# A change to a kernel

A Trainium2 kernel in raw Bass. Each change is traced through the code before it is run; then its result is given, and at the end why.

## The inputs

From the reference program:

~~~python
kernel_name = 'mk_adj_preln_d1_adj_r2_39692c'
_drawn_inputs = setup_inputs
def setup_inputs(seed: int=0):
    np.random.seed(seed)
    _w = jnp.asarray
    def _rec_inputs():
        import jax
        import jax.numpy as jnp
        _gk = jax.random.key(seed)
        x = -0.001547 + 1.001 * jax.random.normal(jax.random.fold_in(_gk, 1), (64, 128, 128), jnp.float32)
        _w = (1.0 + jnp.arange(128, dtype=jnp.float32)) ** (-0.5)
        _w = _w / _w.mean()
        _pij = jnp.clip(0.125 * _w[:, None] * _w[None, :], 0.0, 1.0)
        _a = jax.random.uniform(jax.random.fold_in(_gk, 2), (64, 128, 128)) < _pij
        _a = jnp.logical_or(_a, jnp.swapaxes(_a, -1, -2))
        _a = jnp.logical_or(_a, jnp.eye(128, dtype=bool))
        _af = _a.astype(jnp.float32)
        _af = _af * jax.random.uniform(jax.random.fold_in(_gk, 3), (64, 128, 128), jnp.float32, 0.05, 4.99997)
        adj = _af
        return (x, adj)
    x, adj = _rec_inputs()
    def _L0_gnn_setup():
        import jax, jax.numpy as jnp
        import numpy as np
        B, N, NAB, NF, NG = (8, 128, 128, 128, 64)
        CUTOFF = 5.0
        LN2 = float(np.log(2.0))
        def ssp(x):
            return jax.nn.softplus(x) - LN2
        key = jax.random.key(seed)
        ks = jax.random.split(key, 12)
        r = jax.random.normal(ks[0], (B, N, NAB), dtype=jnp.float32)
        e = jax.random.uniform(ks[1], (B, N, N), dtype=jnp.float32) * CUTOFF
        A = (jax.random.uniform(ks[2], (B, N, N)) < 0.3).astype(jnp.float32)
        s = 0.05
        W1 = jax.random.normal(ks[3], (NF, NG), dtype=jnp.float32) * s
        b1 = jnp.zeros((NF,), jnp.float32)
        W2 = jax.random.normal(ks[4], (NF, NF), dtype=jnp.float32) * s
        b2 = jnp.zeros((NF,), jnp.float32)
        Wa = jax.random.normal(ks[5], (NF, NAB), dtype=jnp.float32) * s
        Wd1 = jax.random.normal(ks[6], (NAB, NF), dtype=jnp.float32) * s
        bd1 = jnp.zeros((NAB,), jnp.float32)
        Wd2 = jax.random.normal(ks[7], (NAB, NAB), dtype=jnp.float32) * s
        bd2 = jnp.zeros((NAB,), jnp.float32)
        return {'r': r, 'e': e, 'A': A, 'W1': W1, 'b1': b1, 'W2': W2, 'b2': b2, 'Wa': Wa, 'Wd1': Wd1, 'bd1': bd1, 'Wd2': Wd2, 'bd2': bd2}
    _L0_gnn_all = _L0_gnn_setup()
    _L0_gnn_in = {k: v for k, v in _L0_gnn_all.items() if k in ('W1', 'b1', 'W2', 'b2', 'Wa', 'Wd1', 'bd1', 'Wd2', 'bd2')}
    del _L0_gnn_all
    return {'x': x, 'adj': adj, 'L0_gnn_W1': _L0_gnn_in['W1'], 'L0_gnn_b1': _L0_gnn_in['b1'], 'L0_gnn_W2': _L0_gnn_in['W2'], 'L0_gnn_b2': _L0_gnn_in['b2'], 'L0_gnn_Wa': _L0_gnn_in['Wa'], 'L0_gnn_Wd1': _L0_gnn_in['Wd1'], 'L0_gnn_bd1': _L0_gnn_in['bd1'], 'L0_gnn_Wd2': _L0_gnn_in['Wd2'], 'L0_gnn_bd2': _L0_gnn_in['bd2']}
def setup_inputs(seed=0):
    import zlib
    import numpy as np
    out = dict(_drawn_inputs(seed))
    spreads = {'L0_gnn_b1': (0.0, 0.1),
     'L0_gnn_b2': (0.0, 0.1),
     'L0_gnn_bd1': (0.0, 0.346),
     'L0_gnn_bd2': (0.0, 0.1)}
    factors = {}
    for name, (base, spread) in spreads.items():
        noise = np.random.default_rng([zlib.crc32(name.encode()), seed]).standard_normal(out[name].shape)
        drawn = base * np.exp(spread * noise) if base else spread * noise
        out[name] = jnp.asarray(drawn.astype(out[name].dtype))
    for name, factor in factors.items():
        out[name] = (out[name] * factor).astype(out[name].dtype)
    return out
~~~

## The kernel

This version passes the check below. Lines that stand in the diff are not repeated here, as marked.

~~~python
import numpy as np
import concourse.bass as bass
from concourse import mybir
# ... lines 4 to 18 stand in the diff
COEFF = float(np.float32(-0.5) / (WIDTH * WIDTH))
LN2 = 0.6931471805599453
# ... lines 21 to 34 stand in the diff
    fp32 = mybir.dt.float32
# ... lines 36 to 41 stand in the diff
            return ctx.enter_context(nc.sbuf_tensor(name, shape, dt))
        def ps(name, shape):
            return ctx.enter_context(nc.psum_tensor(name, shape, fp32))
        def sem(name):
            return ctx.enter_context(nc.semaphore(name))
        weights_sb = sb("weights_sb", [P, sum(COLUMNS.values())])
        def columns_of(name):
            names = list(COLUMNS)
            first = sum(COLUMNS[other] for other in names[:names.index(name)])
            return weights_sb[:, first:first + COLUMNS[name]]
        offs_col = columns_of("neg_offsets")
        b1_col, bd1_col = columns_of("b1"), columns_of("bd1")
        w1_nat = columns_of("w1")
        w1_sb = columns_of("w1_t")
        ident = columns_of("identity")
# ... lines 57 to 62 stand in the diff
        z_bound = sb("z_bound", [P, 2])
        z_most = sb("z_most", [1, 1])
# ... lines 65 to 98 stand in the diff
        own_step = sem("own_step")
# ... lines 100 to 215 stand in the diff
                dve.drain()
                nc.vector.bn_aggr(mean_var[:, :], stats[:, :]).then_inc(mean_done, 1)
                dve.wait_ge(mean_done, b + 1)
                nc.vector.tensor_scalar(var_eps[:, :], mean_var[:, 1:2], EPS, None, ALU.add).then_inc(var_ready, 1)
            def normalise(b):
# ... lines 221 to 238 stand in the diff
            def softplus_hidden(turn):
# ... lines 240 to 286 stand in the diff
                instruction.then_inc(own_step, 1)
                dve.wait_ge(own_step, steps[0])
            dve.wait_ge(batch_in, LOADS)
            norm_stats(0)
            dve.wait_ge(weights_in, WEIGHTS)
            own(nc.vector.scalar_tensor_tensor(out=w1_abs[:, :], in0=w1_nat[:, :], scalar=-1.0, in1=w1_nat[:, :],
                                               op0=ALU.mult, op1=ALU.max))
            own(nc.vector.scalar_tensor_tensor(out=z_bound[:, 1:2], in0=b1_col[:, :], scalar=-1.0, in1=b1_col[:, :],
                                               op0=ALU.mult, op1=ALU.max))
            own(nc.vector.tensor_reduce(z_bound[:, 0:1], w1_abs[:, :], AX, ALU.add))
            nc.vector.tensor_tensor(z_bound[:, 0:1], z_bound[:, 0:1], z_bound[:, 1:2], ALU.add).then_inc(bound_ready, 1)
            own(nc.vector.tensor_scalar(b1_shift[:, :], b1_col[:, :], -LN2, None, ALU.add))
            dve.wait_ge(bound_row, 1)
# ... lines 300 to 348 stand in the diff
            def ln_hidden(turn):
# ... lines 350 to 491 stand in the diff
    from concourse.bass_utils import run_bass_kernel_spmd
    distances = adj.reshape(B, GROUPS, QUARTERS, QT, 2, N).transpose(0, 2, 4, 3, 1, 5).reshape(B, QUARTERS, 2, QT, HALF)
    parts = {
        "neg_offsets": np.tile(-OFFSETS, 2).reshape(P, 1), "b1": L0_gnn_b1.reshape(P, 1), "bd1": L0_gnn_bd1.reshape(P, 1),
        "w1": L0_gnn_W1, "w1_t": np.tile(L0_gnn_W1.T, (2, 1)), "identity": np.eye(P, dtype=np.float32),
        "wa_t": L0_gnn_Wa.T, "w2_t": L0_gnn_W2.T, "wd1_t": L0_gnn_Wd1.T, "wd2_t": L0_gnn_Wd2.T,
        "b2": np.tile(L0_gnn_b2, (P, 1)), "bd2": np.tile(L0_gnn_bd2, (P, 1)),
    }
    arrays = {
        "x_t": x.transpose(1, 0, 2), "adj_t": adj.transpose(2, 0, 1), "distances": distances,
        "weights": np.concatenate([parts[name] for name in COLUMNS], axis=1),
    }
    arrays = {k: np.ascontiguousarray(v) for k, v in arrays.items()}
    nc = bacc.Bacc("TRN2", target_bir_lowering=False, num_devices=1)
    args = [nc.dram_tensor(k, v.shape, mybir.dt.from_np(v.dtype), kind="ExternalInput").ap() for k, v in arrays.items()]
    out_t = nc.dram_tensor("out_t", (P, B, F), mybir.dt.float32, kind="ExternalOutput").ap()
    gnn_kernel(nc, *args, out_t)
    got = run_bass_kernel_spmd(nc, [arrays], core_ids=[0]).results[0]["out_t"]
    return np.ascontiguousarray(got.transpose(1, 0, 2))
~~~

## The check

Each version is built for the chip and then run in the instruction-level simulator with its race detector on. The run must end, and the outputs must be finite and agree with the reference within bounds. A version can fail by a data race, a semaphore race, a deadlock, NaN or inf, wrong values, a read of memory that it has not written, or a refusal by the build. The simulator fills memory that was never written with NaN and refuses most reads of bytes that still belong to an earlier tile.

## Change 1, to the kernel above

~~~diff
--- before.py
+++ after.py
@@ -4,15 +4,16 @@
 from contextlib import ExitStack
 B, N, F, M = 64, 128, 128, 64
 P = 128
-ROWS_PER_TILE = 8
-TILES = N // ROWS_PER_TILE
 GROUPS = 4
 ROWS = N // GROUPS
 HALF = GROUPS * N
 QUARTERS = 4
-QT = TILES // QUARTERS
-SPLIT = 2
+QT = 4
+TILES = QUARTERS * QT
 PAIRS = TILES // 2
+CHUNKS = 4
+RING = 4
+R_RING = 4
 CUTOFF = 5.0
 OFFSETS = np.arange(M, dtype=np.float32) * np.float32(CUTOFF / (M - 1))
 WIDTH = OFFSETS[1] - OFFSETS[0]
@@ -21,14 +22,10 @@
 EXP_CEILING = 2.0 ** 60
 SAFE_Z = 40.0
 EPS = 1e-5
-SLOT_Y, SLOT_HIDDEN, SLOT_X, SLOT_RF, SLOT_OUT = 2, 4, 10, 12, 14
-SLOTS = [SLOT_Y, SLOT_HIDDEN, SLOT_X, SLOT_RF, SLOT_OUT]
-STEP_STATS, STEP_NORM = 5, 7
-STEP_LOADED = STEP_STATS
-QUARTER_STEPS = [6, 8, 12, 15]
-STEP_EXP, STEP_CEILING, STEP_LN, STEP_SOFTPLUS = 5, 7, 9, 11
-DIAG_STEP = ROWS + 1
-FIRST_SLOTS = 2
+SLOT_FIRST, SLOT_SECOND = 2, 5
+STEP_STATS, STEP_NORM, STEP_SQUARE_A = 0, 1, 1
+STEP_EXP, STEP_CEILING, STEP_LN, STEP_SOFTPLUS = 3, 3, 4, 4
+SLOTS = 4
 COLUMNS = {"neg_offsets": 1, "b1": 1, "bd1": 1, "w1": M, "w1_t": F, "identity": P, "wa_t": F, "w2_t": F,
            "wd1_t": F, "wd2_t": F, "b2": F, "bd2": F}
 def gnn_kernel(nc, x_t, adj_t, distances, weights, out_t):
@@ -36,6 +33,7 @@
     ALU = mybir.AluOpType
     ACT = mybir.ActivationFunctionType
     AX = mybir.AxisListType.X
+    squares = nc.dram_tensor("squares", (B, QUARTERS, 2, QT, HALF), fp32, kind="Internal").ap()
     ctx = ExitStack()
     with ctx:
         def sb(name, shape, dt=fp32):
@@ -57,6 +55,7 @@
         wa_sb, w2_sb = columns_of("wa_t"), columns_of("w2_t")
         wd1_sb, wd2_sb = columns_of("wd1_t"), columns_of("wd2_t")
         b2_all, bd2_all = columns_of("b2"), columns_of("bd2")
+        b2_col = sb("b2_col", [P, 1])
         w1_abs = sb("w1_abs", [P, M])
         b1_shift = sb("b1_shift", [P, 1])
         power_col = sb("power_col", [P, 1])
@@ -65,34 +64,38 @@
         z_safe = sb("z_safe", [1, 1], mybir.dt.int32)
         x_sb = sb("x_sb", [P, 2, F])
         adj_sb = sb("adj_sb", [P, 2, N])
-        diag = sb("diag", [P, N * DIAG_STEP])
+        adj_sq = sb("adj_sq", [P, N])
         stats = sb("stats", [P, 6])
         mean_var = sb("mean_var", [P, 2])
         var_eps = sb("var_eps", [P, 1])
         rstd = sb("rstd", [P, 1])
         xn = sb("xn", [P, F])
         xnt = sb("xnt", [P, N])
-        rf = sb("rf", [P, 2, F])
-        rf_b2 = sb("rf_b2", [P, F])
+        rft_next = sb("rft_next", [P, N])
+        rft = sb("rft", [P, N])
+        zeros = sb("zeros", [P, N])
         x_bd2 = sb("x_bd2", [P, 4, F])
-        y_sb = sb("y_sb", [P, F])
+        y_now = sb("y_now", [P, N])
         yt = sb("yt", [P, N])
         zd = sb("zd", [P, N])
         soft_d = sb("soft_d", [P, N])
         hd = sb("hd", [P, N])
         out_sb = sb("out_sb", [P, F])
-        dist_wide = sb("dist_wide", [P, QUARTERS, QT, HALF])
+        dist_wide = sb("dist_wide", [P, RING, 2, HALF])
+        sq_wide = sb("sq_wide", [P, RING, 2, 2, HALF])
         sq = sb("sq", [P, 2, 2, HALF])
-        gauss = sb("gauss", [P, 4, HALF])
-        soft = sb("soft", [P, 2, 2 * HALF])
-        h = sb("h", [P, 2, 2 * HALF])
-        msg = sb("msg", [P, 4, 2, HALF])
-        z_ps = ps("z_ps", [P, 2, 2 * HALF])
-        slot_ps = ps("slot_ps", [P, P])
-        filt_ps = ps("filt_ps", [P, 2, HALF])
-        y_ps = ps("y_ps", [P, HALF])
+        gauss = sb("gauss", [P, 2, 2, HALF])
+        soft = sb("soft", [P, CHUNKS * HALF])
+        h = sb("h", [P, 2, CHUNKS, HALF])
+        factor = sb("factor", [P, R_RING, 2, HALF])
+        product = sb("product", [P, CHUNKS, HALF])
+        z_ps = ps("z_ps", [P, CHUNKS, HALF])
+        filt_ps = ps("filt_ps", [P, CHUNKS, HALF])
+        z_all = z_ps[:, :, :].rearrange("p c e -> p (c e)")
+        slot_a, slot_b = z_ps[:, CHUNKS - 1, 0:P], z_ps[:, CHUNKS - 1, P:2 * P]
         first_ps = filt_ps[:, 0, 0:P]
         bound_ps = filt_ps[0:1, 1, 0:P]
+        b2_ps = filt_ps[:, 2, 0:P]
         weights_in = sem("weights_in")
         batch_in = sem("batch_in")
         cleared = sem("cleared")
@@ -100,116 +103,163 @@
         bound_ready = sem("bound_ready")
         bound_row = sem("bound_row")
         flag_set = sem("flag_set")
-        diag_zeroed = sem("diag_zeroed")
-        diag_set = sem("diag_set")
-        wide_in = [sem(f"wide_in_{k}") for k in range(QUARTERS)]
+        adj_squared = sem("adj_squared")
+        squares_stored = sem("squares_stored")
+        dist_in = [sem(f"dist_in_{k}") for k in range(RING)]
+        sq_in = [sem(f"sq_in_{k}") for k in range(RING)]
         sq_done = sem("sq_done")
         gauss_done = sem("gauss_done")
         z_ready = sem("z_ready")
+        z_taken = sem("z_taken")
         exp_done = sem("exp_done")
         clamp_done = sem("clamp_done")
         ln_done = sem("ln_done")
         h_done = sem("h_done")
-        filt_ready = sem("filt_ready")
-        msg_done = sem("msg_done")
-        summed = sem("summed")
-        y_done = sem("y_done")
+        half_a = sem("half_a")
+        half_b = sem("half_b")
+        filt_a = sem("filt_a")
+        filt_b = sem("filt_b")
+        filt_taken = sem("filt_taken")
+        factor_done = sem("factor_done")
+        y_ready = sem("y_ready")
+        rft_set = sem("rft_set")
         slot_ready = sem("slot_ready")
         slot_done = sem("slot_done")
         mean_done = sem("mean_done")
         var_ready = sem("var_ready")
         rstd_done = sem("rstd_done")
         xn_done = sem("xn_done")
-        rf_b2_done = sem("rf_b2_done")
         soft_d_exp = sem("soft_d_exp")
         soft_d_cut = sem("soft_d_cut")
         soft_d_ln = sem("soft_d_ln")
         hd_done = sem("hd_done")
         out_written = sem("out_written")
-        FILT_CREDIT, MSG_CREDIT, Y_CREDIT, OUT_CREDIT = 2, 8, 1, 32
-        def slot_count(b, slot):
-            return FIRST_SLOTS + len(SLOTS) * b + SLOTS.index(slot) + 1
+        A_CREDIT, B_CREDIT, TAKEN_CREDIT, Y_CREDIT, OUT_CREDIT = 2, 6, 16, 1, 32
+        FIRST_SLOTS = 3
+        LOADS = 16 * 2
+        WEIGHTS = 16
+        def slots_before(b):
+            return FIRST_SLOTS + SLOTS * b
+        def loads_of(b, p):
+            return 16 * ((PAIRS // RING) * b + p // RING + 1)
         block = ctx.enter_context(nc.Block())
-        LOADS = 16 * 2
         @block.sync
         def _(sp):
             def load(b, buf):
                 sp.dma_start(x_sb[:, buf, :], x_t[:, b, :]).then_inc(batch_in, 16)
-                sp.dma_start(adj_sb[:, buf, :], adj_t[:, b, :]).then_inc(batch_in, 16)
-            def load_wide(k, source):
-                for u in range(2):
-                    sp.dma_start(dist_wide[u * M:(u + 1) * M, k, :, :],
-                                 distances[source, k, u, :, :].partition_broadcast(M)).then_inc(wide_in[k], 16)
-            def batch(b, following, stores):
-                for k in range(QUARTERS):
-                    sp.wait_ge(sq_done, PAIRS * b + QT // 2 * (k + 1))
-                    load_wide(k, b + 1)
-                    if k == 1:
-                        sp.wait_ge(diag_set, QUARTERS * (b + 1) + 1)
+                flat = distances[b, :, :, :, :].rearrange("k u t (r e) -> (k u t r) e", e=N)
+                sp.dma_start(adj_sb[:, buf, :], flat).then_inc(batch_in, 16)
+            def load_dist(b, p):
+                t = 2 * (p % 2)
+                source = distances[b, p // 2, :, t:t + 2, :].unsqueeze(1).broadcast_to([2, M, 2, HALF])
+                sp.dma_start(dist_wide[:, p % RING, :, :], source).then_inc(dist_in[p % RING], 16)
+            def store_squares(b):
+                sp.wait_ge(adj_squared, b + 1)
+                flat = squares[b, :, :, :, :].rearrange("k u t (r e) -> (k u t r) e", e=N)
+                sp.dma_start(flat, adj_sq[:, :]).then_inc(squares_stored, 16)
+            def load_squares(b, p):
+                t = 2 * (p % 2)
+                sp.dma_start(sq_wide[:, p % RING, :, :, :],
+                             squares[b, p // 2, :, t:t + 2, :].partition_broadcast(P)).then_inc(sq_in[p % RING], 16)
+            def batch(b, following, last):
+                for p in range(PAIRS):
+                    g = b * PAIRS + p
+                    ahead = p + 6
+                    if not last or ahead < PAIRS:
+                        sp.wait_ge(sq_done, g + 3)
+                        load_dist(b + ahead // PAIRS, ahead % PAIRS)
+                    if p == 2 and not last:
+                        store_squares(b + 1)
+                    ahead = p + RING
+                    if not last or ahead < PAIRS:
+                        if ahead == PAIRS:
+                            sp.wait_ge(squares_stored, 16 * (b + 2))
+                        sp.wait_ge(factor_done, 2 * g + 2)
+                        load_squares(b + ahead // PAIRS, ahead % PAIRS)
+                    if p == SLOT_FIRST + 1 and following is not None:
+                        sp.wait_ge(xn_done, b + 1)
+                        sp.wait_ge(adj_squared, b + 1)
+                        sp.wait_ge(rstd_done, b + 1)
                         load(following, b % 2)
-                if stores:
-                    sp.wait_ge(slot_done, slot_count(b, SLOT_OUT))
-                    sp.dma_start(out_t[:, b - 1, :], out_sb[:, :]).then_inc(out_written, 16)
             sp.sem_inc(out_written, OUT_CREDIT)
-            load_wide(0, 0)
+            load_dist(0, 0)
             load(0, 0)
             sp.dma_start(weights_sb[:, :], weights).then_inc(weights_in, 16)
-            for k in range(1, QUARTERS):
-                load_wide(k, 0)
+            load_dist(0, 1)
+            store_squares(0)
+            load_dist(0, 2)
+            load_dist(0, 3)
+            sp.wait_ge(squares_stored, 16)
+            for p in range(RING):
+                load_squares(0, p)
             sp.wait_ge(batch_in, LOADS)
             load(1, 1)
+            for p in range(RING, RING + 2):
+                sp.wait_ge(sq_done, p - RING + 1)
+                load_dist(0, p)
+            def store(b, count):
+                sp.wait_ge(slot_done, count)
+                sp.dma_start(out_t[:, b, :], out_sb[:, :]).then_inc(out_written, 16)
             batch(0, 2, False)
             with sp.Fori(1, B - 2) as b:
-                batch(b, b + 2, True)
-            batch(B - 2, B - 1, True)
-            for k in range(2):
-                sp.wait_ge(sq_done, PAIRS * (B - 1) + QT // 2 * (k + 1))
-                load_wide(k, B - 1)
-            for b, count in ((B - 1, slot_count(B - 1, SLOT_OUT)), (B, slot_count(B, SLOT_HIDDEN) + 1)):
-                sp.wait_ge(slot_done, count)
-                sp.dma_start(out_t[:, b - 1, :], out_sb[:, :]).then_inc(out_written, 16)
+                batch(b, b + 2, False)
+                store(b - 1, slots_before(b + 1))
+            batch(B - 2, None, False)
+            store(B - 3, slots_before(B - 1))
+            batch(B - 1, None, True)
+            store(B - 2, slots_before(B - 1) + 2)
+            store(B - 1, slots_before(B - 1) + 4)
             sp.wait_ge(out_written, OUT_CREDIT + 16 * B)
-        WEIGHTS = 16
         @block.gpsimd
         def _(pool):
-            def set_diag(b, q):
-                r = ROWS // QUARTERS
-                to = diag[:, :].rearrange("p (c r s) -> p c r s", c=GROUPS, r=ROWS)[:, :, q * r:(q + 1) * r, 0]
-                a = adj_sb[:, b % 2, :].rearrange("p (c r) -> p c r", c=GROUPS)[:, :, q * r:(q + 1) * r]
-                nc.gpsimd.tensor_tensor(to, a, a, ALU.mult).then_inc(diag_set, 1)
             def norm_help(b):
                 nc.gpsimd.tensor_tensor(x_bd2[:, b % 4, :], x_sb[:, b % 2, :], bd2_all[:, :], ALU.add)
                 pool.wait_ge(var_ready, b + 1)
                 nc.gpsimd.tensor_tensor(rstd[:, :], var_eps[:, :], power_col[:, :], ALU.pow).then_inc(rstd_done, 1)
-            def rf_by_b2(b, count):
-                pool.wait_ge(slot_done, count)
-                nc.gpsimd.tensor_tensor(rf_b2[:, :], rf[:, b % 2, :], b2_all[:, :], ALU.mult).then_inc(rf_b2_done, 1)
-            nc.gpsimd.memset(diag[:, :], 0.0).then_inc(diag_zeroed, 1)
-            pool.wait_ge(batch_in, LOADS)
-            pool.wait_ge(weights_in, WEIGHTS)
-            pool.wait_ge(cleared, 3)
-            norm_help(0)
-            pool.wait_ge(diag_zeroed, 1)
-            for q in range(QUARTERS):
-                set_diag(0, q)
-            rf_by_b2(0, FIRST_SLOTS)
-            with pool.Fori(0, B) as b:
+            def square_adj(b, stored):
+                if stored is not None:
+                    pool.wait_ge(squares_stored, stored)
+                nc.gpsimd.tensor_tensor(adj_sq[:, :], adj_sb[:, b % 2, :], adj_sb[:, b % 2, :],
+                                        ALU.mult).then_inc(adj_squared, 1)
+            def take_rft(b):
+                pool.drain()
+                pool.wait_ge(slot_done, slots_before(b))
+                nc.gpsimd.tensor_tensor(rft[:, :], rft_next[:, :], zeros[:, :], ALU.add).then_inc(rft_set, 1)
+                pool.wait_ge(rft_set, b + 1)
+            def factors(b, n):
+                t = b * TILES + n
+                p = n // 2
+                pool.wait_ge(sq_in[p % RING], loads_of(b, p))
+                pool.wait_ge(filt_taken, TAKEN_CREDIT - 2 * (R_RING - 1) + 2 * t)
+                nc.gpsimd.tensor_tensor(
+                    factor[:, n % R_RING, :, :].rearrange("p u (c j) -> p u c j", c=GROUPS),
+                    sq_wide[:, p % RING, :, n % 2, :].rearrange("p u (c j) -> p u c j", c=GROUPS),
+                    rft[:, None, None, :].broadcast_to([P, 2, GROUPS, N]), ALU.mult).then_inc(factor_done, 1)
+            def batch(b, last):
+                take_rft(b)
                 for n in range(TILES):
-                    if n == STEP_LOADED:
+                    factors(b, n)
+                    if last:
+                        continue
+                    if n == 2 * STEP_STATS + 1:
                         pool.wait_ge(batch_in, LOADS * (b + 2))
                         norm_help(b + 1)
-                    if n == SLOT_RF + 1:
-                        rf_by_b2(b + 1, slot_count(b, SLOT_RF))
-                    if n in QUARTER_STEPS:
-                        q = QUARTER_STEPS.index(n)
-                        pool.wait_ge(summed, MSG_CREDIT + 2 * TILES * b + 2 * QT * (q + 1))
-                        set_diag(b + 1, q)
+                    if n == 2 * STEP_SQUARE_A + 1:
+                        square_adj(b + 1, 16 * (b + 1))
+            pool.wait_ge(batch_in, LOADS)
+            square_adj(0, None)
+            pool.wait_ge(weights_in, WEIGHTS)
+            pool.wait_ge(cleared, 4)
+            norm_help(0)
+            with pool.Fori(0, B - 1) as b:
+                batch(b, False)
+            batch(B - 1, True)
         @block.vector
         def _(dve):
-            dve.sem_inc(msg_done, FILT_CREDIT)
-            dve.sem_inc(y_done, Y_CREDIT)
-            nc.vector.memset(y_sb[:, :], 0.0).then_inc(cleared, 1)
+            dve.sem_inc(filt_taken, TAKEN_CREDIT)
+            nc.vector.memset(yt[:, :], 0.0).then_inc(cleared, 1)
             nc.vector.memset(x_bd2[:, 3, :], 0.0).then_inc(cleared, 1)
+            nc.vector.memset(zeros[:, :], 0.0).then_inc(cleared, 1)
             nc.vector.memset(power_col[:, :], -0.5).then_inc(cleared, 1)
             def norm_stats(b):
                 nc.vector.bn_stats(stats[:, :], x_sb[:, b % 2, :])
@@ -221,18 +271,14 @@
                 dve.wait_ge(rstd_done, b + 1)
                 nc.vector.tensor_scalar(xn[:, :], x_sb[:, b % 2, :], mean_var[:, 0:1], rstd[:, 0:1],
                                         ALU.subtract, ALU.mult).then_inc(xn_done, 1)
-            def take_x(src, count):
-                dve.wait_ge(slot_ready, count)
+            def take_x(src):
                 nc.vector.tensor_scalar(xnt[:, :], src, 0.0, None, ALU.max).then_inc(slot_done, 1)
-            def take_rf(b, src, count):
-                dve.wait_ge(slot_ready, count)
-                nc.vector.tensor_copy(rf[:, b % 2, :], src).then_inc(slot_done, 1)
-            def take_y(count):
-                dve.wait_ge(slot_ready, count)
-                nc.vector.tensor_copy(yt[:, :], slot_ps[:, :]).then_inc(slot_done, 1)
-            def take_hidden(count):
-                dve.wait_ge(slot_ready, count)
-                nc.vector.tensor_scalar(zd[:, :], slot_ps[:, :], bd1_col[:, 0:1], None, ALU.add).then_inc(slot_done, 1)
+            def take_rf(b, src):
+                if b is not None:
+                    dve.wait_ge(rft_set, b)
+                nc.vector.tensor_copy(rft_next[:, :], src).then_inc(slot_done, 1)
+            def take_hidden(src):
+                nc.vector.tensor_scalar(zd[:, :], src, bd1_col[:, 0:1], None, ALU.add).then_inc(slot_done, 1)
             def cut_hidden(turn):
                 dve.wait_ge(soft_d_exp, turn)
                 nc.vector.tensor_scalar(soft_d[:, :], soft_d[:, :], EXP_CEILING, None, ALU.min).then_inc(soft_d_cut, 1)
@@ -240,47 +286,75 @@
                 dve.wait_ge(soft_d_ln, turn)
                 nc.vector.scalar_tensor_tensor(out=hd[:, :], in0=zd[:, :], scalar=-LN2, in1=soft_d[:, :],
                                                op0=ALU.add, op1=ALU.max).then_inc(hd_done, 1)
-            def take_out(b, count, written):
-                dve.wait_ge(slot_ready, count)
+            def take_out(b, src, written):
                 dve.wait_ge(out_written, written)
-                nc.vector.tensor_tensor(out_sb[:, :], slot_ps[:, :], x_bd2[:, b % 4, :], ALU.add).then_inc(slot_done, 1)
-            def slot(b, n):
-                if n == SLOT_Y:
-                    take_y(slot_count(b, n))
-                if n == SLOT_HIDDEN:
-                    take_hidden(slot_count(b, n))
-                if n == SLOT_X:
-                    take_x(slot_ps[:, :], slot_count(b, n))
-                if n == SLOT_RF:
-                    take_rf(b + 1, slot_ps[:, :], slot_count(b, n))
-                if n == SLOT_OUT:
-                    take_out(b + 3, slot_count(b, n), 16 * b + 16)
-            def between(b, n):
-                if n == STEP_STATS:
+                nc.vector.tensor_tensor(out_sb[:, :], src, x_bd2[:, b % 4, :], ALU.add).then_inc(slot_done, 1)
+            def slot(b, p, last):
+                if p == SLOT_FIRST:
+                    dve.wait_ge(slot_ready, slots_before(b) + 2 - last)
+                    take_hidden(slot_b)
+                    if not last:
+                        take_x(slot_a)
+                if p == SLOT_SECOND:
+                    dve.wait_ge(slot_ready, slots_before(b) + 4 - 2 * last)
+                    take_out(b + 3, slot_b, 16 * b + 16)
+                    if not last:
+                        take_rf(b + 1, slot_a)
+            def take_y(b):
+                dve.wait_ge(filt_taken, TAKEN_CREDIT + CHUNKS * PAIRS * b)
+                nc.vector.tensor_copy(yt[:, :], y_now[:, :]).then_inc(y_ready, 1)
+            def between(b, p, last):
+                if p == STEP_STATS and not last:
                     dve.wait_ge(batch_in, LOADS * (b + 2))
                     norm_stats(b + 1)
-                if n == STEP_NORM:
+                if p == STEP_NORM and not last:
                     normalise(b + 1)
-                if n == STEP_CEILING:
+                if p == STEP_CEILING:
                     cut_hidden(b + 1)
-                if n == STEP_SOFTPLUS:
+                if p == STEP_SOFTPLUS:
                     softplus_hidden(b + 1)
-            def clamp(tile, buf):
-                dve.wait_ge(exp_done, tile + 1)
-                nc.vector.tensor_scalar(soft[:, buf, :], soft[:, buf, :], EXP_CEILING, None, ALU.min).then_inc(clamp_done, 1)
-            def messages(t, b, n):
-                buf = n % 4
-                slot(b, n)
-                for u in range(2):
-                    dve.wait_ge(filt_ready, 2 * t + u + 1)
-                    dve.wait_ge(summed, 2 * t + u + 1)
-                    nc.vector.tensor_tensor(msg[:, buf, u, :].rearrange("p (c f) -> p c f", c=GROUPS),
-                                            filt_ps[:, u, :].rearrange("p (c f) -> p c f", c=GROUPS),
-                                            rf[:, b % 2, None, :].broadcast_to([P, GROUPS, F]),
-                                            ALU.mult).then_inc(msg_done, 1)
-            def take_sum(b):
-                dve.wait_ge(summed, MSG_CREDIT + 2 * TILES * (b + 1))
-                nc.vector.tensor_copy(y_sb[:, :], y_ps[:, 0:F]).then_inc(y_done, 1)
+            def chunk(b, p, c):
+                g = b * PAIRS + p
+                n = 2 * p + c // 2
+                if c == 1:
+                    dve.wait_ge(filt_a, A_CREDIT + g + 1)
+                else:
+                    dve.wait_ge(filt_b, B_CREDIT + 3 * g + (c + 3) // 2)
+                dve.wait_ge(factor_done, b * TILES + n + 1)
+                for r in range(GROUPS):
+                    i = r * ROWS + 2 * n + c % 2
+                    edges = slice(r * N, (r + 1) * N)
+                    last = nc.vector.scalar_tensor_tensor(
+                        out=product[:, c, edges], in0=filt_ps[:, c, edges], scalar=b2_col[:, 0:1],
+                        in1=factor[:, n % R_RING, c % 2, edges], op0=ALU.add, op1=ALU.mult,
+                        accum_out=y_now[:, i:i + 1])
+                last.then_inc(filt_taken, 1)
+            def clamp(g):
+                dve.wait_ge(exp_done, g + 1)
+                nc.vector.tensor_scalar(soft[:, :], soft[:, :], EXP_CEILING, None, ALU.min).then_inc(clamp_done, 1)
+            def softplus(g, buf):
+                dve.wait_ge(ln_done, g + 1)
+                nc.vector.scalar_tensor_tensor(out=h[:, buf, :, :].rearrange("p c e -> p (c e)"), in0=z_all,
+                                               scalar=b1_shift[:, 0:1], in1=soft[:, :],
+                                               op0=ALU.add, op1=ALU.max).then_inc(h_done, 1)
+                dve.wait_ge(h_done, g + 1)
+                dve.sem_inc(z_taken, 1)
+            def batch(b, last, safe_z):
+                dve.wait_ge(y_ready, Y_CREDIT + b)
+                for p in range(PAIRS):
+                    chunk(b, p, 0)
+                    if safe_z:
+                        slot(b, p, last)
+                    chunk(b, p, 1)
+                    chunk(b, p, 2)
+                    if not safe_z:
+                        if not last or p + 1 < PAIRS:
+                            clamp(b * PAIRS + p + 1)
+                            softplus(b * PAIRS + p + 1, (p + 1) % 2)
+                        slot(b, p, last)
+                    between(b, p, last)
+                    chunk(b, p, 3)
+                take_y(b + 1)
             steps = [0]
             def own(instruction):
                 steps[0] += 1
@@ -300,49 +374,58 @@
             own(nc.vector.tensor_reduce(z_most[:, :], bound_ps, AX, ALU.max))
             nc.vector.tensor_scalar(z_safe[:, :], z_most[:, :], SAFE_Z, None, ALU.is_le).then_inc(flag_set, 1)
             normalise(0)
-            take_x(first_ps, 1)
-            take_rf(0, first_ps, 2)
+            dve.wait_ge(slot_ready, 1)
+            nc.vector.tensor_copy(b2_col[:, :], b2_ps[:, 0:1]).then_inc(slot_done, 1)
+            dve.wait_ge(slot_ready, 2)
+            take_x(first_ps)
+            dve.wait_ge(slot_ready, 3)
+            take_rf(None, first_ps)
+            dve.wait_ge(slot_done, FIRST_SLOTS)
             dve.wait_ge(flag_set, 1)
             safe = dve.value_load(z_safe[0:1, 0:1], min_val=0, max_val=1)
             with dve.If(safe > 0):
-                with dve.Fori(0, B) as b:
-                    for n in range(TILES):
-                        t = b * TILES + n
-                        messages(t, b, n)
-                        between(b, n)
-                    take_sum(b)
+                with dve.Fori(0, B - 1) as b:
+                    batch(b, False, True)
+                batch(B - 1, True, True)
             with dve.Else():
-                clamp(0, 0)
-                with dve.Fori(0, B) as b:
-                    for n in range(TILES):
-                        t = b * TILES + n
-                        buf = n % 2
-                        dve.wait_ge(ln_done, t + 1)
-                        nc.vector.scalar_tensor_tensor(out=h[:, buf, :], in0=z_ps[:, buf, :], scalar=b1_shift[:, 0:1],
-                                                       in1=soft[:, buf, :], op0=ALU.add, op1=ALU.max).then_inc(h_done, 1)
-                        clamp(t + 1, 1 - buf)
-                        messages(t, b, n)
-                        between(b, n)
-                    take_sum(b)
-            take_y(slot_count(B, SLOT_Y))
-            take_hidden(slot_count(B, SLOT_HIDDEN))
+                clamp(0)
+                softplus(0, 0)
+                with dve.Fori(0, B - 1) as b:
+                    batch(b, False, False)
+                batch(B - 1, True, False)
+            dve.wait_ge(slot_ready, slots_before(B - 1) + 3)
+            take_hidden(slot_b)
             cut_hidden(B + 1)
             softplus_hidden(B + 1)
-            take_out(B - 1, slot_count(B, SLOT_HIDDEN) + 1, 16 * B + 16)
+            dve.wait_ge(slot_ready, slots_before(B - 1) + 4)
+            take_out(B - 1, slot_b, 16 * B + 16)
         @block.scalar
         def _(act):
-            def square(b, n):
-                k = n % TILES // QT
-                act.wait_ge(wide_in[k], 32 * (b + n // TILES + 1))
-                nc.scalar.activation(sq[:, n // 2 % 2, :, :], dist_wide[:, k, n % QT:n % QT + 2, :], ACT.Square,
+            def square(b, p, used):
+                if used is not None:
+                    act.wait_ge(gauss_done, used)
+                act.wait_ge(dist_in[p % RING], loads_of(b, p))
+                nc.scalar.activation(sq[:, p % 2, :, :], dist_wide[:, p % RING, :, :], ACT.Square,
                                      bias=offs_col[:, 0:1]).then_inc(sq_done, 1)
-            def gaussians(b, n):
-                act.wait_ge(sq_done, PAIRS * b + n // 2 + 1)
-                nc.scalar.activation(gauss[:, n % 4:n % 4 + 2, :], sq[:, n // 2 % 2, :, :], ACT.Exp,
-                                     scale=COEFF).then_inc(gauss_done, 1)
-            def exp_z(tile, buf):
-                act.wait_ge(z_ready, tile + 1)
-                nc.scalar.activation(soft[:, buf, :], z_ps[:, buf, :], ACT.Exp, bias=b1_col[:, 0:1]).then_inc(exp_done, 1)
+            def gaussians(b, p):
+                act.wait_ge(sq_done, PAIRS * b + p + 1)
+                nc.scalar.activation(gauss[:, p % 2, :, :], sq[:, p % 2, :, :], ACT.Exp, scale=COEFF).then_inc(gauss_done, 1)
+            def exp_z(g, safe_z, read):
+                act.wait_ge(z_ready, 2 * g + 2)
+                if read is not None:
+                    act.wait_ge(h_done, read)
+                nc.scalar.activation(soft[:, :], z_all, ACT.Exp,
+                                     bias=b1_col[:, 0:1]).then_inc(z_taken if safe_z else exp_done, 1)
+            def ln_z(g, buf, safe_z):
+                act.wait_ge(filt_a, A_CREDIT - 1 + g)
+                act.wait_ge(filt_b, B_CREDIT - 3 + 3 * g)
+                if safe_z:
+                    act.wait_ge(z_taken, g + 1)
+                    nc.scalar.activation(h[:, buf, :, :].rearrange("p c e -> p (c e)"), soft[:, :], ACT.Ln, bias=0.5,
+                                         scale=0.5).then_inc(h_done, 1)
+                else:
+                    act.wait_ge(clamp_done, g + 1)
+                    nc.scalar.activation(soft[:, :], soft[:, :], ACT.Ln, bias=0.5, scale=0.5).then_inc(ln_done, 1)
             def exp_hidden(count):
                 act.wait_ge(slot_done, count)
                 nc.scalar.activation(soft_d[:, :], zd[:, :], ACT.Exp).then_inc(soft_d_exp, 1)
@@ -350,142 +433,138 @@
                 act.wait_ge(soft_d_cut, turn)
                 nc.scalar.activation(soft_d[:, :], soft_d[:, :], ACT.Ln, bias=0.5,
                                      scale=0.5).then_inc(soft_d_ln, 1)
-            def between(b, n):
-                if n == STEP_EXP:
-                    exp_hidden(slot_count(b, SLOT_HIDDEN))
-                if n == STEP_LN:
-                    ln_hidden(b + 1)
+            def batch(b, last, safe_z):
+                for p in range(PAIRS):
+                    g = b * PAIRS + p
+                    more = not last or p + 2 < PAIRS
+                    over = (p + 2) // PAIRS
+                    if more:
+                        square(b + over, (p + 2) % PAIRS, g + 1)
+                    ln_z(g, p % 2, safe_z)
+                    if more:
+                        gaussians(b + over, (p + 2) % PAIRS)
+                    if p == STEP_EXP:
+                        exp_hidden(slots_before(b) + 1)
+                    if p == STEP_LN:
+                        ln_hidden(b + 1)
+                    if not last or p + 1 < PAIRS:
+                        exp_z(g + 1, safe_z, g + 1)
             nc.scalar.preload_act_table_set("natural_log_exp_and_others")
-            act.wait_ge(cleared, 3)
+            act.wait_ge(cleared, 4)
             act.wait_ge(weights_in, WEIGHTS)
-            for n in (0, 2):
-                square(0, n)
-                gaussians(0, n)
-            square(0, 4)
+            for p in range(2):
+                square(0, p, None)
+                gaussians(0, p)
             act.wait_ge(flag_set, 1)
             safe = act.value_load(z_safe[0:1, 0:1], min_val=0, max_val=1)
-            exp_z(0, 0)
             with act.If(safe > 0):
-                with act.Fori(0, B) as b:
-                    for n in range(TILES):
-                        t = b * TILES + n
-                        buf = n % 2
-                        act.wait_ge(exp_done, t + 1)
-                        nc.scalar.activation(h[:, buf, :], soft[:, buf, :], ACT.Ln, bias=0.5,
-                                             scale=0.5).then_inc(h_done, 1)
-                        if n % 2 == 1:
-                            square(b, n + 5)
-                        exp_z(t + 1, 1 - buf)
-                        if n % 2 == 0:
-                            gaussians(b, n + 4)
-                        between(b, n)
+                exp_z(0, True, None)
+                with act.Fori(0, B - 1) as b:
+                    batch(b, False, True)
+                batch(B - 1, True, True)
             with act.Else():
-                with act.Fori(0, B) as b:
-                    for n in range(TILES):
-                        t = b * TILES + n
-                        buf = n % 2
-                        act.wait_ge(clamp_done, t + 1)
-                        nc.scalar.activation(soft[:, buf, :], soft[:, buf, :], ACT.Ln, bias=0.5,
-                                             scale=0.5).then_inc(ln_done, 1)
-                        if n % 2 == 1:
-                            square(b, n + 5)
-                        exp_z(t + 1, 1 - buf)
-                        if n % 2 == 0:
-                            gaussians(b, n + 4)
-                        between(b, n)
-            exp_hidden(slot_count(B, SLOT_HIDDEN))
+                exp_z(0, False, None)
+                with act.Fori(0, B - 1) as b:
+                    batch(b, False, False)
+                batch(B - 1, True, False)
+            exp_hidden(slots_before(B - 1) + 3)
             ln_hidden(B + 1)
         @block.tensor
         def _(pe):
-            def filter1(b, n):
-                pe.wait_ge(gauss_done, PAIRS * b + n // 2 + 1)
-                for q in range(SPLIT):
-                    for u in range(2):
-                        rows = slice(u * M, (u + 1) * M)
-                        part = slice(q * (HALF // SPLIT), (q + 1) * (HALF // SPLIT))
-                        last = nc.tensor.matmul(z_ps[:, n % 2, u * HALF + part.start:u * HALF + part.stop],
-                                                w1_sb[rows, :], gauss[rows, n % 4, part], start=True, stop=True)
-                last.then_inc(z_ready, 1)
-            def filter2(t, buf):
-                pe.wait_ge(h_done, t + 1)
-                for u in range(2):
-                    pe.wait_ge(msg_done, 2 * t + u + 1)
-                    for c in range(GROUPS):
-                        k = u * HALF + c * N
-                        last = nc.tensor.matmul(filt_ps[:, u, c * F:(c + 1) * F], h[:, buf, k:k + N], w2_sb[:, :],
-                                                start=True, stop=True)
-                    last.then_inc(filt_ready, 1)
-            def start_sum(b):
-                pe.wait_ge(y_done, Y_CREDIT + b)
-                pe.wait_ge(rf_b2_done, b + 1)
-                pe.wait_ge(diag_set, QUARTERS * (b + 1))
-                nc.tensor.matmul(y_ps[:, 0:F], diag[:, 0:N * DIAG_STEP:DIAG_STEP], rf_b2[:, :], start=True, stop=False)
-            def add_up(t, n):
-                for u in range(2):
-                    pe.wait_ge(msg_done, FILT_CREDIT + 2 * t + u + 1)
-                    row = 2 * n + u
-                    for c in range(GROUPS):
-                        columns = c * ROWS * DIAG_STEP + row * ROWS
-                        last = nc.tensor.matmul(y_ps[c * ROWS:c * ROWS + row + 1, 0:F],
-                                                diag[:, columns:columns + row + 1],
-                                                msg[:, n % 4, u, c * F:(c + 1) * F],
-                                                start=False, stop=row == ROWS - 1)
-                    last.then_inc(summed, 1)
-            def transpose_y():
-                nc.tensor.transpose(slot_ps[:, :], y_sb[:, :], ident[:, :]).then_inc(slot_ready, 1)
-            def hidden():
-                nc.tensor.matmul(slot_ps[:, :], wd1_sb[:, :], yt[:, :], start=True, stop=True).then_inc(slot_ready, 1)
+            def filter1(buf, c):
+                t, u = c // 2, c % 2
+                rows = slice(u * M, (u + 1) * M)
+                return nc.tensor.matmul(z_ps[:, c, :], w1_sb[rows, :], gauss[rows, buf, t, :], start=True, stop=True)
+            def filter2(buf, c, part, first):
+                rows = slice(part * M, (part + 1) * M)
+                return nc.tensor.matmul(filt_ps[:, c, :], w2_sb[rows, :], h[rows, buf, c, :],
+                                        start=first, stop=not first)
             def transpose_x(b, to):
                 pe.wait_ge(xn_done, b + 1)
                 nc.tensor.transpose(to, xn[:, :], ident[:, :]).then_inc(slot_ready, 1)
             def project(to):
-                nc.tensor.matmul(to, xnt[:, :], wa_sb[:, :], start=True, stop=True).then_inc(slot_ready, 1)
+                nc.tensor.matmul(to, wa_sb[:, :], xnt[:, :], start=True, stop=True).then_inc(slot_ready, 1)
+            def hidden(turn):
+                pe.wait_ge(y_ready, turn)
+                nc.tensor.matmul(slot_b, wd1_sb[:, :], yt[:, :], start=True, stop=True).then_inc(slot_ready, 1)
             def output(turn):
                 pe.wait_ge(hd_done, turn)
-                nc.tensor.matmul(slot_ps[:, :], hd[:, :], wd2_sb[:, :], start=True, stop=True).then_inc(slot_ready, 1)
-            def slot(b, n):
-                if n in SLOTS:
-                    pe.wait_ge(slot_done, slot_count(b, n) - 1)
-                if n == SLOT_Y:
-                    pe.wait_ge(y_done, Y_CREDIT + b)
-                    transpose_y()
-                if n == SLOT_HIDDEN:
-                    hidden()
-                if n == SLOT_X:
-                    transpose_x(b + 1, slot_ps[:, :])
-                if n == SLOT_RF:
-                    project(slot_ps[:, :])
-                if n == SLOT_OUT:
+                nc.tensor.matmul(slot_b, hd[:, :], wd2_sb[:, :], start=True, stop=True).then_inc(slot_ready, 1)
+            def slot(b, p, last):
+                if p == SLOT_FIRST:
+                    if not last:
+                        transpose_x(b + 1, slot_a)
+                    hidden(Y_CREDIT + b)
+                if p == SLOT_SECOND:
+                    if not last:
+                        pe.wait_ge(slot_done, slots_before(b) + 2)
+                        project(slot_a)
                     output(b + 1)
-            pe.sem_inc(summed, MSG_CREDIT)
-            pe.wait_ge(cleared, 3)
+            def pair(b, p, last):
+                g = b * PAIRS + p
+                buf = p % 2
+                low, high = 0, 1
+                more = not last or p + 2 < PAIRS
+                pe.wait_ge(h_done, g + 1)
+                pe.wait_ge(filt_taken, TAKEN_CREDIT - 3 + CHUNKS * g)
+                filter2(buf, 0, low, True).then_inc(half_a, 1)
+                pe.wait_ge(filt_taken, TAKEN_CREDIT - 2 + CHUNKS * g)
+                filter2(buf, 1, high, True).then_inc(half_b, 1)
+                pe.wait_ge(filt_taken, TAKEN_CREDIT - 1 + CHUNKS * g)
+                filter2(buf, 2, low, True).then_inc(half_a, 1)
+                pe.wait_ge(half_a, 3 * g + 1)
+                filter2(buf, 0, high, False).then_inc(filt_b, 1)
+                pe.wait_ge(half_b, g + 1)
+                filter2(buf, 1, low, False).then_inc(filt_a, 1)
+                pe.wait_ge(half_a, 3 * g + 2)
+                filter2(buf, 2, high, False).then_inc(filt_b, 1)
+                if more:
+                    pe.wait_ge(z_taken, g + 2)
+                    slot(b, p, last)
+                    pe.wait_ge(gauss_done, g + 3)
+                    filter1(buf, 0)
+                    filter1(buf, 1)
+                pe.wait_ge(filt_taken, TAKEN_CREDIT + CHUNKS * g)
+                filter2(buf, 3, low, True).then_inc(half_a, 1)
+                if more:
+                    if p == SLOT_FIRST:
+                        pe.wait_ge(slot_done, slots_before(b) + 2 - last)
+                    if p == SLOT_SECOND:
+                        pe.wait_ge(slot_done, slots_before(b) + 4 - 2 * last)
+                    filter1(buf, 3).then_inc(z_ready, 1)
+                    filter1(buf, 2).then_inc(z_ready, 1)
+                pe.wait_ge(half_a, 3 * g + 3)
+                filter2(buf, 3, high, False).then_inc(filt_b, 1)
+            pe.sem_inc(filt_a, A_CREDIT)
+            pe.sem_inc(filt_b, B_CREDIT)
+            pe.sem_inc(y_ready, Y_CREDIT)
+            pe.wait_ge(cleared, 4)
             pe.wait_ge(weights_in, WEIGHTS)
             pe.wait_ge(bound_ready, 1)
             nc.tensor.matmul(bound_ps, z_bound[:, 0:1], ident[:, :], start=True, stop=True).then_inc(bound_row, 1)
+            nc.tensor.transpose(b2_ps, b2_all[:, :], ident[:, :]).then_inc(slot_ready, 1)
+            transpose_x(0, first_ps)
+            pe.wait_ge(gauss_done, 1)
             filter1(0, 0)
-            transpose_x(0, first_ps)
             filter1(0, 1)
-            pe.wait_ge(slot_done, 1)
+            filter1(0, 2).then_inc(z_ready, 1)
+            filter1(0, 3).then_inc(z_ready, 1)
+            pe.wait_ge(slot_done, 2)
             project(first_ps)
             pe.wait_ge(slot_done, FIRST_SLOTS)
             pe.wait_ge(flag_set, 1)
-            with pe.Fori(0, B) as b:
-                for n in range(TILES):
-                    t = b * TILES + n
-                    buf = n % 2
-                    slot(b, n)
-                    filter2(t, buf)
-                    filter1(b, n + 2)
-                    if n == 1:
-                        start_sum(b)
-                    if n % 2 == 1:
-                        add_up(t - 1, n - 1)
-                        add_up(t, n)
-            pe.wait_ge(y_done, Y_CREDIT + B)
-            transpose_y()
-            pe.wait_ge(slot_done, slot_count(B, SLOT_Y))
-            hidden()
-            pe.wait_ge(slot_done, slot_count(B, SLOT_HIDDEN))
+            pe.wait_ge(z_taken, 1)
+            pe.wait_ge(gauss_done, 2)
+            filter1(1, 0)
+            filter1(1, 1)
+            filter1(1, 2).then_inc(z_ready, 1)
+            filter1(1, 3).then_inc(z_ready, 1)
+            with pe.Fori(0, B - 1) as b:
+                for p in range(PAIRS):
+                    pair(b, p, False)
+            for p in range(PAIRS):
+                pair(B - 1, p, True)
+            hidden(Y_CREDIT + B)
             output(B + 1)
 def kernel(x, adj, L0_gnn_W1, L0_gnn_b1, L0_gnn_W2, L0_gnn_b2, L0_gnn_Wa, L0_gnn_Wd1, L0_gnn_bd1, L0_gnn_Wd2, L0_gnn_bd2):
     import concourse.bacc as bacc
~~~

### Trace

1. Hunks in order.
- Constants: `QT = 4`, `TILES = QUARTERS * QT` = 16, `PAIRS` 8, rings of 4, new slot and step numbers.
- DRAM: new `squares`.
- SBUF: `b2_col`, `adj_sq`, `rft_next`, `rft`, `zeros`, `y_now`, `sq_wide`, `factor` and `product` are new, and `dist_wide` becomes a ring. `diag`, `rf`, `rf_b2`, `y_sb` and `msg` go.
- PSUM: `z_ps` and `filt_ps` have four 2 KiB banks each; `slot_a`/`slot_b` lie in z bank 3.
- Semaphores: `half_a/b`, `filt_a/b`, `filt_taken`, `factor_done`, `y_ready`, `rft_set`, `z_taken`, `dist_in`, `sq_in`, `squares_stored` and `adj_squared` are new.
- Sync: `load_dist` and `load_squares` by pair. Pool: squares, `rft`, factors. Vector: chunk reduction with `accum_out`. Scalar: one `exp_z` and one `ln_z` per pair. Tensor: weights stationary, K split in halves.

2. Space. The large SBUF buffers are 16 (dist) + 32 (sq_wide) + 8 + 8 + 8 + 16 (h) + 16 (factor) + 8 = 112 KiB, plus about 12 KiB of small ones, far below the limit. PSUM is 4 + 4 = 8 banks, an exact fit.

3. Does the row order survive? `distances` is (k,u,t,r,e) with adjacency row r*32+8k+2t+u. `"k u t (r e) -> (k u t r) e"` gives 4*2*4*4 = 128 partitions. `chunk` uses `i = r * ROWS + 2 * n + c % 2`, n = 4k+t, u = c%2: the same row. Middle pair p=5: k=2, t=2..3, n=10,11. `factors` picks `n % 2` for t. This agrees.

4. Algebra. `project` gives Wa·xnt as [feature, node]. `filter2` gives [feature, edge]. The message is (filt + b2)·a²·rf summed over j, and the old `start_sum` supplied the same b2 term. `y_now` is [feature, i], the right operand for `hidden`, so no transpose is needed. `b2_ps` transposes the tiled b2, and column 0 is b2 by feature. The printed lines assume that `accum_out` sums; the Trainium skill does not define that argument.

5. Do different row tiles collide in a bank? Page "TensorE: Matmul & The Clock Gate" says that row groups run concurrently, and the PSUM page says two row tiles in one bank collide. Chunk 0: low, then `pe.wait_ge(half_a, 3 * g + 1)`, then high. Chunk 1: high, `half_b` g+1, low. Chunk 2: `half_a` 3g+2. Chunk 3: `half_a` 3g+3. Every first half is complete before its second. Among the matmuls, `half_a` is raised only by low tiles, `filt_b` only by high ones, `filt_a` only by low ones. `start=first` clears a bank that the first half then covers entirely.

6. `filt_ps` reuse. g=0 waits 13, 14, 15, 16 against credit 16. g=1 waits 17 for chunk 0, and the first chunk of pair 0 raises exactly 17. g=511 waits 2057 = 16+4*510+1. Vector waits `filt_b` at 6+3g+{1,2,3} for c=0,2,3 and `filt_a` at 2+g+1. The setup reads of banks 0 to 2 end before `slot_done` 3 and `flag_set`.

7. z banks. The tail of pair g writes z for g+2 after `z_taken` g+2, which means exp of g+1 is finished. z_ready: pair 0 raises it to 2, pair 1 to 4, and exp waits 2g+2. One increment comes from each row tile, and each follows its own tile's earlier matmul, so all four banks are covered. The next increments cannot arrive before the exp, so another pair cannot meet the wait.

8. Slots in z bank 3. At p=2 the PE writes `slot_a` and `slot_b` after `z_taken`. Vector waits `slots_before(b) + 2`, so both writes are over when it reads. `filter1(buf, 3)` waits `slot_done` +2. At p=5 the numbers are +4. For the last batch they are +1 and +2, and the tail uses +3 and +4. The tail `hidden` waits `y_ready` 65, after the last chunks, hence after the last exp of z. No collision is left in this bank.

9. h, soft, gauss, sq. `ln_z(g)` waits `filt_a` 1+g and `filt_b` 3+3g, which is completion of pair g-2 in the same h buffer. `exp_z(g+1)` waits `h_done` g+1. Gauss for p+2 follows the exp of z for p, so filter1 has read it. sq is guarded by `gauss_done` g+1.

10. Factor ring. Tile t waits 10+2t, and tile t-4 is consumed at 16+2(t-4)+2 = 10+2t. `rft` is rewritten after `pool.drain()` and read after `rft_set` b+1. `take_rf(b+1)` waits `rft_set` b+1 before replacing `rft_next`. `zeros` is covered by `cleared` 4.

11. DMA rings. Pair p+6 goes to slot (p+2)%4 after `sq_done` g+3, the square of p+2. Pairs 4 and 5 wait 1 and 2. `sq_wide` for p+4 waits `factor_done` 2g+2. Each consumer waited the full earlier count, so one DMA per semaphore is in flight, as the DMA page demands. `squares` is read after `squares_stored` 16(b+2), first needed at p=4. `adj_sq` is rewritten only after 16(b+1).

12. Can two loads overlap on `batch_in`? Load b+2 is issued at p=3. The same queue passed `store_squares(b + 1)` at p=2, waiting `adj_squared` b+2, and pool squares b+1 after `batch_in` 32(b+2). So load b+1 has landed. Buffer reads are closed by `xn_done`, `rstd_done` and `adj_squared`.

13. Outputs. `take_out` at batch b waits 16b+16: b=1 needs 32, the credit; b=63 needs 1024 = 32+16*62, stores 0..61. The tail needs 1040. Store b-1 waits all slots of batch b. Slot 3 of `x_bd2` is zero for the dummy at b=0, which is not stored. `take_y` waits all 32 chunks, and the next batch waits `y_ready` before writing `y_now`.

14. Deadlock. Stats at p=0 need pool tile 1 and `batch_in`; norm at p=1 needs `rstd_done`, raised after pool tile 1; transpose at p=2 needs that `xn_done`. exp p=3, cut p=3, ln p=4, softplus p=4, output p=5 run forward. Sync's store(b-2) follows batch b-1 and precedes the need at batch b, p=5. In the other branch vector issues clamp and softplus of g+1 before chunk 3, and the PE needs that `z_taken` before chunk 3. No cycle appears.

15. Operand legality. Pool touches only SBUF, with 4-D patterns. Vector's chunk reads one PSUM tensor and one SBUF tensor. `load_dist` pairs a [2,64,2,512] source with a [128,2,512] destination. The element counts and order match, and the partitions on the SBUF side come from dim 0. Whether the builder demands equal shapes is not printed.

16. Weighing. No ordering fault was found. The riskiest new access is the split accumulation into one `filt_ps` bank from two row tiles, closed by `pe.wait_ge(half_a, 3 * g + 1)` and its companions. What remains is builder acceptance of the 4-D DMA source and the meaning of `accum_out`. The forecast is a pass.

Verdict before the run: it passes the check (chance of passing: 80 in 100).

### Result

The version passed the check.

## Why change 1 passed

A near version failed with a data race:

~~~text
PsumBankConflict: PSUM bank conflict (core 0): DVE READ(z_ps) and the earlier PE WRITE(z_ps) both use PSUM bank 3, partitions 0-31, and nothing orders them: the earlier instruction is PE instruction #6403 and engine DVE is only synchronized with PE instructions through #6402.
Prior Instruction I-3150 :  PE Matmult wait:S[y_ready]>=65 out=[dt.float32@z_ps_set+1664:[[2048, 128], [1, 128]]] in=[dt.float32@yt_set:[[128, 128], [1, 128]], dt.float32@weights_sb_set+579:[[1091, 128], [1, 128]]] start_tensor_calc=True stop_tensor_calc=True tile_size=(128, 128) tile_position=(0, 0)  update:S[slot_ready]++1
[cut]
~~~

From that version to this one:

~~~diff
--- before.py
+++ after.py
@@ -394,9 +394,9 @@
                     batch(b, False, False)
                 batch(B - 1, True, False)
-            dve.wait_ge(slot_ready, slots_before(B - 1) + 2)
+            dve.wait_ge(slot_ready, slots_before(B - 1) + 3)
             take_hidden(slot_b)
             cut_hidden(B + 1)
             softplus_hidden(B + 1)
-            dve.wait_ge(slot_ready, slots_before(B - 1) + 3)
+            dve.wait_ge(slot_ready, slots_before(B - 1) + 4)
             take_out(B - 1, slot_b, 16 * B + 16)
         @block.scalar
~~~

The easiest place to break is the last read of `slot_b`, which shares `z_ps` bank 3 with the slot results. `slots_before(B - 1)` is 3 + 4·63 = 255. The last batch adds two increments of `slot_ready`: `hidden` gives 256 and `output` gives 257. The final `hidden(Y_CREDIT + B)` gives 258 and `output(B + 1)` gives 259. The vector engine therefore has to wait for +3 before `take_hidden(slot_b)` and for +4 before the last `take_out`, and the printed lines do so.

The near version waited for +2 and +3. The value 257 was already reached by the last batch's own `output`, so that wait did not cover the final hidden matmul. The message fits: the earlier PE write I-3150 waits `y_ready` >= 65, writes `z_ps` at offset 1664 (bank 3, column 128, which is `slot_b`) and increments `slot_ready`. DVE was ordered only through PE instruction #6402, while the write is #6403. The message does not print the read's instruction; it is likely `take_hidden(slot_b)`.

The rule comes from the PSUM page and the message: two engines on one bank and quadrant need an order between them. Elsewhere in that bank, `z_taken` and the `slot_done` waits hold the PE back.

On a chip. No chip run of this version is shown, and a pass in the simulator leaves that open.

The trace in hindsight. The forecast was right. Step 8 decided it, with "the tail uses +3 and +4", though without adding up the counts. Step 2 is false in "about 12 KiB of small ones": the small buffers come to about 14.5 KiB, still far below the limit. Steps 4 and 15 left the meaning of `accum_out` and the 4-D DMA source open; the pass settles both for the builder and the simulator.

To carry over. When the last batch skips some uses of a shared PSUM slot, recount each tail wait as the number of increments through the very matmul whose result is read, since a count one lower may already be met by an earlier result in the same place.
